# A change to a kernel

A Trainium2 kernel in raw Bass. Each change is traced through the code before it is run; then its result is given, and at the end why.

## The inputs

From the reference program:

~~~python
kernel_name = 'mk_sandwich_d2_jaxref_r8_4a3301'
~~~

The reference program's inputs, by name, type and shape:

~~~text
L0_attn_x: float32 [2, 1024, 128]
L0_attn_Wq: float32 [512, 128]
L0_attn_Wk: float32 [512, 128]
L0_attn_Wv: float32 [1024, 128]
L0_ffn_gate_w: float32 [8, 128]
L0_ffn_w1: float32 [8, 128, 128]
L0_ffn_b1: float32 [8, 128]
L0_ffn_w2: float32 [8, 128, 128]
L0_ffn_b2: float32 [8, 128]
L0_ffn_w3: float32 [8, 128, 128]
L0_ffn_b3: float32 [8, 128]
L0_ffn_sw1: float32 [256, 128]
L0_ffn_sw2: float32 [256, 128]
L0_ffn_sw3: float32 [128, 256]
L1_attn_Wq: float32 [128, 128]
L1_attn_bq: float32 [128]
L1_attn_Wk: float32 [128, 128]
L1_attn_bk: float32 [128]
L1_attn_Wv: float32 [128, 128]
L1_attn_bv: float32 [128]
L1_attn_Wo: float32 [128, 128]
L1_attn_bo: float32 [128]
L1_ffn_wqkv: float32 [2, 128, 1536]
L1_ffn_q_scale: float32 [2, 64]
L1_ffn_k_scale: float32 [2, 64]
L1_ffn_wo: float32 [2, 512, 128]
L1_ffn_ln_g: float32 [2, 128]
L1_ffn_ln_b: float32 [2, 128]
L1_ffn_w1: float32 [2, 128, 682]
L1_ffn_b1: float32 [2, 682]
L1_ffn_w2: float32 [2, 341, 128]
L1_ffn_b2: float32 [2, 128]
~~~

## The kernel

This version passes the check below. Parts that the changes do not touch are left out, as marked.

~~~python
from contextlib import ExitStack
import concourse.bass as bass
from concourse import mybir
F32 = mybir.dt.float32
BF16 = mybir.dt.bfloat16
U32 = mybir.dt.uint32
ALU = mybir.AluOpType
ACT = mybir.ActivationFunctionType
AX_X = mybir.AxisListType.X
P = 128
D = 128
BATCH, SEQ = 2, 1024
TOK = BATCH * SEQ
TILES = TOK // P
QT = SEQ // P
CH = 512
NCH = TOK // CH
# ... lines 18 to 20 left out
PAIRS = H0 // 2
E0, HE, I0 = 8, 128, 256
H1, HD1 = 16, 8
GROUPS = H1 // 4
STRIP = 32
DEPTH, H2, HD2, WIN = 2, 8, 64, 64
INNER = H2 * HD2
QK = 8.0
HID = int(D * 4 * 2 / 3)
ARENA = 15360
NPB = 4
class Chain:
    def __init__(self, eng, sem, base=0):
        self.eng, self.sem, self.base, self.n = eng, sem, base, 0
# ... lines 35 to 39 left out
    def step(self, ins):
        self.link(ins)
        self.settle()
def build(nc, a, out, UNTIL=4):
    with ExitStack() as ctx:
        def sb(name, shape, dt=F32):
            return ctx.enter_context(nc.sbuf_tensor(name, shape, dt))
        def sem(name):
            return ctx.enter_context(nc.semaphore(name))
        x_sb = sb("x_sb", [P, TILES, D])
        xn = sb("xn", [P, TILES, D])
        xT = sb("xT", [P, TOK])
        yT = sb("yT", [P, TOK])
        ident = sb("ident", [P, P])
# ... lines 54 to 58 left out
        ps = ctx.enter_context(nc.psum_tensor("ps", [P, 8, CH], F32))
        q_st = sb("q_st", [P, SEQ])
        k_st = sb("k_st", [P, SEQ])
        v_st = sb("v_st", [P, QT, 256])
        probs = sb("probs", [P, NPB, SEQ])
        probsT = sb("probsT", [P, 2, QT, CH])
        negmax = sb("negmax", [P, 2 * STRIP])
        rowsum = sb("rowsum", [P, 2 * STRIP])
        rrow = sb("rrow", [P, 2 * STRIP])
# ... lines 68 to 75 stand in the diff
        def carve(at, *shape):
            n = 1
            for x in shape:
                n *= x
            v = arena[:, at:at + n]
            if len(shape) > 1:
                names = "abcd"[:len(shape)]
                v = v.rearrange(f"p ({' '.join(names)}) -> p {' '.join(names)}",
                                **{c: x for c, x in zip(names[1:], shape[1:])})
            return v, at + n
        fnat, at = carve(0, 30, P)
        gnat = sb("gnat", [STRIP, P])
        fT, at = carve(at, E0 + 1, 3, P)
        swT, at = carve(at, 6, P)
# ... lines 90 to 92 left out
        sel_f, at = carve(at, E0, 2, P)
        sel_f = sel_f[0:STRIP]
        sel, at = carve(at, (E0 + 1) * P)
# ... lines 96 to 101 left out
        e_sel = work2[0:STRIP, 2304:2560].bitcast(BF16).rearrange("p (s n c) -> p s n c", s=2, n=2)
        ws = probsT[:, :, :, :].rearrange("p a k c -> p (a k) c")
        e_xs, e_mask, e_h, e_t3, e_t = (ws[:, 2 * i:2 * i + 2, :] for i in range(5))
        e_sg, e_sh = ws[:, 10:12, :], ws[:, 12:14, :]
        gw = probs[:, 0, :].rearrange("p (n t e) -> p n t e", t=TILES, e=E0)
# ... lines 107 to 127 stand in the diff
        M1 = [(0, P), (P, P), (2 * P, HID - 2 * P)]
        SUB = P // WIN
        w4qkv = work2[:, :].rearrange("p (l n) -> p l n", l=DEPTH)
        w4o = w0v[:, 0:4, :].rearrange("p s c -> p (s c)").rearrange("p (l n c) -> p l n c", l=DEPTH, c=P)
        b4 = sb("b4", [P, DEPTH, 9])
# ... lines 133 to 135 left out
        rot_c, at = carve(0, TILES, 2, HD2)
        rot_s, at = carve(at, TILES, 2, HD2)
        base_c, at = carve(at, QT, 2, HD2)
        base_s, at = carve(at, QT, 2, HD2)
        mask_f, at = carve(at, 2, P)
        hT, at = carve(at, WIN + TOK)
        l_qkv, at = carve(at, 3 * INNER)
        l_o, at = carve(at, 4, P)
        l_up, at = carve(at, 2 * HID)
        l_down, at = carve(at, 3, P)
        w4up, at = carve(at, DEPTH, 2 * HID)
        w4down, at = carve(at, DEPTH, 3, P)
        qk_scale, at = carve(at, DEPTH, 2, HD2)
        hq, at = carve(at, 2, P)
        hv, at = carve(at, 2, P + WIN)
# ... lines 151 to 174 left out
        s_ld_c = sem("s_ld_c")
        s_ld_z = sem("s_ld_z")
# ... lines 177 to 182 left out
        s_xT = sem("s_xT")
# ... lines 184 to 230 left out
        s_e_x3 = sem("s_e_x3")
        s_e_h = sem("s_e_h")
        s_e_t3 = sem("s_e_t3")
# ... lines 234 to 248 stand in the diff
        s_c_negmax = sem("s_c_negmax")
        s_c_exp = sem("s_c_exp")
        s_c_transA = sem("s_c_transA")
        s_c_transB = sem("s_c_transB")
        s_c_evA = sem("s_c_evA")
        s_c_evB = sem("s_c_evB")
        s_c_pv = sem("s_c_pv")
        s_c_o = sem("s_c_o")
        s_c_rr = sem("s_c_rr")
        s_c_rrp = sem("s_c_rrp")
        s_c_rT = sem("s_c_rT")
        s_c_bc = sem("s_c_bc")
        s_c_oT = sem("s_c_oT")
        s_c_bp = sem("s_c_bp")
        s_c_by = sem("s_c_by")
# ... lines 264 to 306 left out
        s_f_a = sem("s_f_a")
        s_f_ge = sem("s_f_ge")
        s_f_u = sem("s_f_u")
# ... lines 310 to 315 stand in the diff
            for b in range(BATCH):
                sp.dma_start(x_sb[:, b * QT:(b + 1) * QT, :],
                             a["L0_attn_x"][b].rearrange("(t p) d -> p t d", p=P)).then_inc(s_ld_x, 16)
            sp.dma_start(ident[:, :], a["c_ident"]).then_inc(s_ld_w0, 16)
            sp.dma_start(wnat[:, 0:4, :], a["L0_attn_Wq"].rearrange("(n p) d -> p n d", p=P)).then_inc(s_ld_w0, 16)
            sp.dma_start(wnat[:, 4:8, :], a["L0_attn_Wk"].rearrange("(n p) d -> p n d", p=P)).then_inc(s_ld_w0, 16)
            sp.dma_start(wnat[:, 8:16, :], a["L0_attn_Wv"].rearrange("(n p) d -> p n d", p=P)).then_inc(s_ld_w0, 16)
            for i, w in enumerate(("L0_ffn_w1", "L0_ffn_w2", "L0_ffn_w3")):
                sp.dma_start(fnat[:, 8 * i:8 * i + 8, :], a[w].rearrange("e h d -> h e d")).then_inc(s_ld_f, 16)
            sp.dma_start(fnat[:, 24:26, :], a["L0_ffn_sw1"].rearrange("(n p) d -> p n d", p=P)).then_inc(s_ld_f, 16)
            sp.dma_start(fnat[:, 26:28, :], a["L0_ffn_sw2"].rearrange("(n p) d -> p n d", p=P)).then_inc(s_ld_f, 16)
            sp.dma_start(fnat[:, 28:30, :], a["L0_ffn_sw3"].rearrange("d (n i) -> d n i", n=2)).then_inc(s_ld_f, 16)
            for i, w in enumerate(("L0_ffn_gate_w", "L0_ffn_b1", "L0_ffn_b2", "L0_ffn_b3")):
# ... lines 329 to 336 stand in the diff
            sp.dma_start(b3o[:, :], a["L1_attn_bo"].rearrange("(d o) -> d o", o=1)).then_inc(s_ld_c, 16)
            sp.wait_ge(s_ld_z, 1)
            for j in range(4):
# ... lines 340 to 352 stand in the diff
            sp.dma_start(mask_f, a["c_mask"]).then_inc(s_ld_r, 16)
            sp.dma_start(w4up[:, :, :], a["L1_ffn_w1"].rearrange("l d n -> d l n")).then_inc(s_ld_d, 16)
            for l in range(DEPTH):
                for m, (r, n) in enumerate(M1):
                    sp.dma_start(w4down[0:n, l, m, :], a["L1_ffn_w2"][l, r:r + n, :]).then_inc(s_ld_d, 16)
                    for part in range(2):
                        sp.dma_start(b4[0:n, l, 3 * part + m:3 * part + m + 1],
                                     a["L1_ffn_b1"][l, HID * part + r:HID * part + r + n]
                                     .rearrange("(d o) -> d o", o=1)).then_inc(s_ld_d, 16)
                for m, w in enumerate(("L1_ffn_b2", "L1_ffn_ln_g", "L1_ffn_ln_b")):
                    sp.dma_start(b4[:, l, 6 + m:7 + m], a[w][l].rearrange("(d o) -> d o", o=1)).then_inc(s_ld_d, 16)
                for m, w in enumerate(("L1_ffn_q_scale", "L1_ffn_k_scale")):
                    sp.dma_start(qk_scale[:, l, m, :], a[w][l].partition_broadcast(P)).then_inc(s_ld_d, 16)
            sp.wait_ge(s_res, UNTIL)
            for b in range(BATCH):
                sp.dma_start(out[b].rearrange("(t p) d -> p t d", p=P),
                             x_sb[:, b * QT:(b + 1) * QT, :]).then_inc(s_out, 16)
            sp.wait_ge(s_out, 16 * BATCH)
# ... lines 371 to 382 left out
        def _(pe):
# ... lines 384 to 423 left out
            def a_proj_v(b, m):
                pe.wait_ge(s_a_q, m)
                for half, done in ((0, s_a_projv0), (1, s_a_projv1)):
                    if half:
                        pe.wait_ge(s_a_k, m)
                    for i in range(4):
                        kt = 4 * half + i
# ... lines 431 to 439 left out
            with pe.Fori(0, PAIRS) as p:
                for b in range(BATCH):
                    n0 = 2 * NU * p + NU * b
                    m = 2 * p + b
                    def scores(u):
                        r, qt = R0 * (u // QT), u % QT
                        if u == 0:
                            pe.wait_ge(s_a_q, m + 1)
                            pe.wait_ge(s_a_k, m + 1)
                            pe.wait_ge(s_a_v0, m + 1)
                        elif u == 1:
                            pe.wait_ge(s_a_v1, m + 1)
                        else:
                            pe.wait_ge(s_a_exp, n0 + u - 1)
                        for n in range(2):
                            ins = pe.matmul(ps[:, 2 * (u % 2) + n, :], q_st[r:r + R0, qt * P:(qt + 1) * P],
                                            k_st[r:r + R0, n * CH:(n + 1) * CH], start=True, stop=True)
                        ins.then_inc(s_a_scores, 1)
# ... lines 458 to 572 left out
                    if k >= 1:
                        down(k - 1)
                down(2 * NCH - 1)
# ... lines 576 to 629 stand in the diff
                        pe.wait_ge(s_c_evA, n0 + u + 1)
                        for kt in range(min(4, qt + 1)):
                            ins = pe.transpose(ps[:, 4, kt * P:(kt + 1) * P],
# ... lines 633 to 692 stand in the diff
            with pe.Fori(0, DEPTH) as l:
                T0 = TILES * l
                def proj_qk(t, par):
# ... lines 696 to 704 left out
                def step(t, par):
# ... lines 706 to 817 left out
        def _(dve):
            ch = Chain(dve, s_dve)
# ... lines 820 to 835 left out
            def norm_out(k):
# ... lines 837 to 841 left out
                for t in range(TILES):
                    ch.link(dve.tensor_scalar(xn[:, t, :], ps[:, t // 4, (t % 4) * P:(t % 4 + 1) * P],
                                              mv[:, t, 0:1], rstd[:, t:t + 1], ALU.subtract, ALU.mult))
# ... lines 845 to 854 stand in the diff
            dve.sem_inc(s_a_oadd, 1)
            dve.wait_ge(s_ld_x, 16 * BATCH)
            norm_in(0)
            for g, dst in enumerate((w0q[:, 0:4, :], w0k[:, 0:4, :], w0v[:, 0:2, :], w0v[:, 2:4, :])):
                dve.wait_ge(s_w0p, g + 1)
                ch.link(dve.tensor_copy(dst, ps[:, 4 + g, :].rearrange("p (n c) -> p n c", n=dst.shape[1])))
            ch.settle()
# ... lines 862 to 884 left out
            dve.memset(yT[:, :], 0.0).then_inc(s_a_ozero, 1)
            def a_evac_k(m):
                dve.wait_ge(s_a_projk, m)
                dve.tensor_copy(k_st[:, :].rearrange("p (n c) -> p n c", n=2), ps[:, 2:4, :]).then_inc(s_a_k, 1)
# ... lines 889 to 895 left out
            with dve.Fori(0, PAIRS) as p:
                for b in range(BATCH):
# ... lines 898 to 904 left out
                    def rrecip(u):
                        dve.wait_ge(s_a_exp, n0 + u + 1)
                        dve.reciprocal(rrow[:, u:u + 1], rowsum[:, u:u + 1]).then_inc(s_a_rrow, 1)
# ... lines 908 to 966 left out
            dve.sem_inc(s_G, 1)
# ... lines 968 to 977 left out
            with dve.Fori(0, E0 // 2) as i:
# ... lines 979 to 987 left out
                for k in range(2 * NCH):
# ... lines 989 to 999 left out
                    dve.scalar_tensor_tensor(out=e_t[:, k % 2, :], in0=ps[:, 7, :], scalar=e_b[:, s, 1:2],
                                             in1=e_t3[:, k % 2, :], op0=ALU.add, op1=ALU.mult)\
# ... lines 1002 to 1004 left out
                    if k == NCH + 1:
                        e_weights(0, 2 * i + 2, s_e_wA)
            norm_out(1)
# ... lines 1008 to 1031 stand in the diff
                        dve.wait_ge(s_c_scores, n0 + u + 1)
                        if u >= 2:
                            dve.wait_ge(s_c_exp, n0 + u - 1)
                        dve.sem_inc(s_c_go, 1)
                        s2 = ps[:, 2 * (u % 2):2 * (u % 2) + 2, :].rearrange("p n c -> p (n c)")[:, 0:w]
                        dve.tensor_tensor_reduce(c_sb[:, u % 2, 0:w], s2, c_T[:, j, SEQ - w:SEQ], 1.0, -3.0e38,
                                                 ALU.add, ALU.max, cmax[:, u:u + 1]).then_inc(s_c_bias, 1)
                        dve.wait_ge(s_c_bias, n0 + u + 1)
                        dve.tensor_scalar(negmax[:, u:u + 1], cmax[:, u:u + 1], -1.0, None, ALU.mult)\
                           .then_inc(s_c_negmax, 1)
                    def copy_out(u):
                        j, qt = u % 4, u // 4
                        if qt >= 4:
                            dve.wait_ge(s_c_transB, h0 + u - CU // 2 + 1)
                            dve.tensor_copy(c_pT[:, qt % 2, j, 4:qt + 1, :],
                                            ps[:, 5, 0:(qt - 3) * P].rearrange("p (k c) -> p k c", c=P))\
                               .then_inc(s_c_evB, 1)
                    for u in range(CU):
# ... lines 1050 to 1063 stand in the diff
            ch.link(dve.tensor_copy(ident_b[:, :], ident[:, :]))
            ch.link(dve.memset(hT[:, :], 0.0))
            ch.link(dve.memset(d_kT[:, :, :, :], 0.0))
            dve.wait_ge(s_ld_r, 16 * 3)
            ch.link(dve.tensor_copy(mask_b, mask_f[:, 1:2, :].to_broadcast([P, TILES, P])))
            ch.settle()
# ... lines 1070 to 1073 left out
            dve.wait_ge(s_xT, NCH * 4)
            dve.sem_inc(s_d_init, 1)
            PER_LAYER = 42
            with dve.Fori(0, DEPTH) as l:
# ... lines 1078 to 1102 left out
                dve.sem_inc(s_d_wst, 1)
# ... lines 1104 to 1130 left out
                def step(t, par):
                    n = T0 + t
                    if exists(t, 2):
                        rotate(t + 2, par)
                    if exists(t, -1):
                        dve.wait_ge(s_d_pt, n)
                        dve.tensor_copy(d_pT[:, :, :].rearrange("p h c -> p (h c)"),
                                        ps[:, 4:6, :].rearrange("p n c -> p (n c)")).then_inc(s_d_pT, 1)
                    if exists(t, 0):
                        dve.wait_ge(s_d_s, n + 1)
                        dve.tensor_reduce(d_nm[:, par, :], ps[:, 6:8, :].rearrange("p n (h c) -> p (n h) c", c=P),
                                          AX_X, ALU.max).then_inc(s_d_nm, 1)
                        dve.wait_ge(s_d_nm, n + 1)
                        dve.tensor_scalar(d_nm8[:, par, :], d_nm[:, par, :], -QK, None, ALU.mult)\
                           .then_inc(s_d_nm8, 1)
                    if exists(t, -2):
                        dve.wait_ge(s_d_w, n - 1)
                        z = xT[:, bass.ds((t - 2) * P, P)]
                        dve.tensor_tensor(z, ps[:, 3, 0:P], z, ALU.add).then_inc(s_d_z, 1)
                    if exists(t, 3):
                        copy_hq(t + 3, 1 - par)
                    if exists(t, 1):
                        copy_hv(t + 1, 1 - par)
                    if exists(t, 0):
                        dve.wait_ge(s_d_e, n + 1)
                        dve.reciprocal(d_rr[:, par, :], d_sum[:, par, :]).then_inc(s_d_rr, 1)
# ... lines 1157 to 1202 left out
        def _(act):
# ... lines 1204 to 1223 left out
            with act.Fori(0, PAIRS) as p:
                for b in range(BATCH):
                    n0 = 2 * NU * p + NU * b
                    m = 2 * p + b
                    def soft(u):
                        act.wait_ge(s_a_negmax, n0 + u + 1)
                        if u >= NPB:
                            act.wait_ge(s_a_trans, 2 * (n0 + u - NPB) + 2)
                        s2 = ps[:, 2 * (u % 2):2 * (u % 2) + 2, :].rearrange("p n c -> p (n c)")
                        act.activation(probs[:, u % NPB, :], s2, ACT.Exp, bias=negmax[:, u:u + 1],
                                       accum_out=rowsum[:, u:u + 1]).then_inc(s_a_exp, 1)
# ... lines 1235 to 1250 left out
            act.activation(gw[:, 1], gw[:, 0], ACT.Exp).then_inc(s_gexp, 1)
            for k in range(2 * NCH):
# ... lines 1253 to 1258 left out
                if k >= 3 and k % 2 == 1:
                    c = k // 2 - 1
                    act.wait_ge(s_sh_z, c + 1)
                    act.copy(yT[:, c * CH:(c + 1) * CH], ps[:, 4 + c % 2, :]).then_inc(s_sh_y, 1)
            act.wait_ge(s_sh_z, NCH)
            act.copy(yT[:, (NCH - 1) * CH:NCH * CH], ps[:, 4 + (NCH - 1) % 2, :]).then_inc(s_sh_y, 1)
            for g in range(NCH):
                act.wait_ge(s_gTp, g + 1)
                act.copy(gT[:, g * CH:(g + 1) * CH], ps[0:STRIP, 6 + g % 2, :]).then_inc(s_gT, 1)
            with act.Fori(0, E0 // 2) as i:
                n0 = 2 * NCH * i
                def mask(k):
# ... lines 1271 to 1273 left out
                    act.copy(e_mask[:, k % 2, :], ps[:, 2, :]).then_inc(s_e_mask, 1)
                mask(0)
                for k in range(2 * NCH):
# ... lines 1277 to 1279 left out
                    act.activation(e_h[:, k % 2, :], ps[:, 3 + k % 2, :], ACT.Silu,
                                   bias=e_b[:, k // NCH, 0:1]).then_inc(s_e_h, 1)
            norm_out(1)
# ... lines 1283 to 1299 stand in the diff
                    m = 2 * g + b
                    h0 = CU // 2 * m
                    def soft(u):
                        qt = u // 4
                        w = (qt + 1) * P
                        act.wait_ge(s_c_negmax, n0 + u + 1)
                        if u >= NPB:
                            v = u - NPB
                            if v // 4 >= 4:
# ... lines 1309 to 1316 stand in the diff
                        act.wait_ge(s_c_transA, n0 + u + 1)
# ... lines 1318 to 1340 stand in the diff
                               bias=bias_y[:, 0:1]).then_inc(s_c_yc, 1)
            act.wait_ge(s_c_yc, NCH)
            act.sem_inc(s_y[2], 1)
            norm_out(2)
            norm_in(3)
            with act.Fori(0, DEPTH) as l:
# ... lines 1347 to 1351 left out
                def step(t, par):
                    n = T0 + t
                    if exists(t, 0):
                        act.wait_ge(s_d_qkt, n + 1)
                        act.copy(d_qT, ps[:, 4, :].rearrange("p (m c) -> p m c", m=4)).then_inc(s_d_qT, 1)
                        act.copy(d_kT[:, par, :, :], ps[:, 5, :].rearrange("p (m c) -> p m c", m=4))\
                           .then_inc(s_d_kT, 1)
                    if exists(t, 2):
                        square(t + 2, par)
                    if exists(t, 0):
                        act.wait_ge(s_d_vp, n + 1)
                        act.copy(d_va[:, par, :], ps[:, 2, :])
                        act.copy(d_vs[:, par, :], ps[:, 3, :]).then_inc(s_d_v, 1)
                        act.wait_ge(s_d_nm8, n + 1)
                        for h in range(H2):
                            ins = act.activation(d_p[:, par, h, :], ps[:, 6 + h // 4, (h % 4) * P:(h % 4 + 1) * P],
                                                 ACT.Exp, bias=d_nm8[:, par, h:h + 1], scale=QK,
                                                 accum_out=d_sum[:, par, h:h + 1])
                        ins.then_inc(s_d_e, 1)
                    if exists(t, -1):
                        act.wait_ge(s_d_o, n)
                        act.copy(d_o[:, 1 - par, :, :], ps[:, 2, :].rearrange("p (m c) -> p m c", m=4))\
                           .then_inc(s_d_oT, 1)
# ... lines 1375 to 1378 left out
                act.activation(sd[:, :], mv[:, :, 1], ACT.Sqrt, bias=eps_c[:, 0:1]).then_inc(s_f_sd, 1)
                for g in range(NCH):
                    act.wait_ge(s_f_xp, NCH * l + g + 1)
                    act.activation(yT[:, g * CH:(g + 1) * CH], ps[:, 4 + g, :], ACT.Identity,
                                   bias=l_b[:, 8:9], scale=l_b[:, 7:8]).then_inc(s_f_yT, 1)
                for c in range(NCH):
                    for m, (r, n) in enumerate(M1):
# ... lines 1386 to 1389 left out
                        act.activation(gbuf[0:n, c % 2, m, :], ps[0:n, m, :], ACT.Gelu,
                                       bias=l_b[0:n, 3 + m:4 + m]).then_inc(s_f_ge, 1)
            norm_out(3)
        @block.gpsimd
        def _(pool):
# ... lines 1395 to 1405 left out
            pool.sem_inc(s_e_y, 2)
            pool.wait_ge(s_sh_y, NCH)
            with pool.Fori(0, E0 // 2) as i:
                for k in range(2 * NCH):
                    c = k % NCH
                    y = yT[:, c * CH:(c + 1) * CH]
                    pool.wait_ge(s_e_t, 2 * NCH * i + k + 1)
                    pool.wait_ge(s_e_y, 2 * NCH * i + k + 2)
# ... lines 1414 to 1433 stand in the diff
                def unit_norm(t, par):
                    n = T0 + t
                    kq = d_kq[par]
                    pool.wait_ge(s_d_m, n + 1)
                    pool.tensor_tensor(kq, d_mA[:, par, :], d_mB[:, par, :], ALU.add).then_inc(s_d_add, 1)
# ... lines 1439 to 1445 left out
                def step(t, par):
                    if exists(t, 2):
                        unit_norm(t + 2, par)
                    if exists(t, 0):
                        v = d_p[:, par, :, :]
                        pool.wait_ge(s_d_rr, T0 + t + 1)
                        pool.tensor_tensor(v, v, d_rr[:, par, :].unsqueeze(2).to_broadcast([P, H2, P]), ALU.mult)\
                            .then_inc(s_d_p, 1)
# ... lines 1454 to 1456 left out
def _constants():
    import numpy as np
    f = np.float32
    c = {"c_ident": np.eye(128, dtype=f)}
    e, part, r = np.meshgrid(np.arange(E0), np.arange(2), np.arange(STRIP), indexing="ij")
    pick = np.where(part == 0, (r < 24) & (r % 8 == e), r == 24 + e).astype(f)
    c["c_sel"] = np.ascontiguousarray(np.broadcast_to(pick.transpose(2, 0, 1)[..., None], (STRIP, E0, 2, P)))
    c["c_iota8"] = np.ascontiguousarray(np.broadcast_to(np.arange(E0, dtype=f), (P, TILES, E0)))
# ... lines 1465 to 1471 stand in the diff
    pos = np.arange(SEQ, dtype=f)
    angle = pos[:, None] * (f(1.0) / np.power(f(10000.0), half / f(HD2)))[None, :]
    base = (half + f(0.4 * HD2)) / f(1.4 * HD2)
    scale = np.power(base[None, :], ((pos - SEQ // 2) / f(WIN // 2))[:, None])
    cos, sin = np.cos(angle), np.sin(angle)
    both = lambda u, v: np.concatenate([u, v], axis=1)
# ... lines 1478 to 1484 left out
_INS = [
# ... lines 1486 to 1496 left out
    "L0_ffn_b1",
    "L0_ffn_b2",
    "L0_ffn_b3",
# ... lines 1500 to 1510 stand in the diff
    "L1_ffn_w2",
    "L1_ffn_b1",
    "L1_ffn_b2",
# ... lines 1514 to 1532 left out
~~~

## The check

Each version is built for the chip and then run in the instruction-level simulator with its race detector on. The run must end, and the outputs must be finite and agree with the reference within bounds. A version can fail by a data race, a semaphore race, a deadlock, NaN or inf, wrong values, a read of memory that it has not written, or a refusal by the build. The simulator fills memory that was never written with NaN and refuses most reads of bytes that still belong to an earlier tile. The race detector takes semaphore waits and drains, with what follows from them, as order. Queue order serves between TensorE's matmuls and transposes, except in the row-tile case below; on another engine it does not order a compute instruction's write after an earlier compute instruction's read, whatever the distance. It also counts as data races, when nothing orders them, two engines on one PSUM bank and 32-partition quadrant, reads included; two matmuls from different row tiles of one tiling mode into one bank and quadrant; and two Pool instructions in which different Q7 cores both read or both write the same 16 partitions, the cores being counted from each operand's start partition. A wait on an engine's compute instruction covers its earlier compute instructions. Most reads of SBUF or PSUM bytes last written under another tensor's name are refused, padding included.

## Change 1, to the kernel above

~~~diff
--- before.py
+++ after.py
@@ -68,8 +68,8 @@
         wq_st = sb("wq_st", [P, P])
         wk_st = sb("wk_st", [P, P])
         wv_st = sb("wv_st", [P, 256])
-        w0q = sb("w0q", [P, PAIRS + 1, P])
-        w0k = sb("w0k", [P, PAIRS + 1, P])
+        w0qk = sb("w0qk", [P, 2, PAIRS + 1, P])
+        w0q, w0k = w0qk[:, 0, :, :], w0qk[:, 1, :, :]
         w0v = sb("w0v", [P, PAIRS + 1, 256])
         wnat = probsT[:, 0, :, :].rearrange("p k (n c) -> p (k n) c", c=P)[:, 0:16, :]
         arena = sb("arena", [P, ARENA])
@@ -107,21 +107,27 @@
         gmax = sb("gmax", [P, TILES])
         gsum = sb("gsum", [P, TILES])
         top_i = sb("top_i", [P, TILES, E0], U32)
-        nat3 = sb("nat3", [P, 3, P])
-        w3 = sb("w3", [P, GROUPS + 1, 3, P])
+        nat3 = sb("nat3", [P, 4, P])
+        b3n = sb("b3n", [P, 3])
         w3o = sb("w3o", [P, GROUPS, P])
-        b3 = sb("b3", [P, GROUPS + 1, 3])
         b3o = sb("b3o", [P, 1])
-        c_w = sb("c_w", [P, 3, P])
-        c_b = sb("c_b", [P, 3])
         bias_y = sb("bias_y", [P, 1])
-        slopes = sb("slopes", [P, H1])
+        slopes = sb("slopes", [P, H1 + 4])
         rel = sb("rel", [P, SEQ])
         sel_q = sb("sel_q", [STRIP, QT, P])
+        v_nat = sb("v_nat", [P, TILES, P])
+        scr = nc.dram_tensor("c_parts", (2, 3, BATCH, P, SEQ), BF16, kind="Internal").ap()
+        c_qs = [q_st[:, :].bitcast(BF16).rearrange("p (c n) -> p c n", c=2),
+                yT[:, 0:SEQ].bitcast(BF16).rearrange("p (c n) -> p c n", c=2)]
+        c_ks = [k_st[:, :].bitcast(BF16).rearrange("p (c n) -> p c n", c=2),
+                yT[:, SEQ:TOK].bitcast(BF16).rearrange("p (c n) -> p c n", c=2)]
+        c_v = v_st[:, :, :].rearrange("p a b -> p (a b)").rearrange("p (b k c) -> p b k c", b=2, k=QT)
         c_sb, at = carve(0, 2, SEQ)
         c_T, at = carve(at, 4, SEQ)
-        oT, at = carve(at, GROUPS, TOK)
-        c_o, at = carve(at, 1, SEQ)
+        c_part = arena[:, at:at + 6 * SEQ].bitcast(BF16).rearrange("p (w b n c) -> p w b n c", w=2, b=2, n=3)
+        oT0, at = carve(at, GROUPS, SEQ)
+        oT1, at = carve(at, GROUPS + 1, SEQ)
+        c_o = w0qk[:, :, :, :].rearrange("p a b c -> p (a b c)")[:, 0:SEQ]
         c_rT = sb("c_rT", [STRIP, P])
         cmax = sb("cmax", [P, STRIP])
         c_pT = probsT[:, :, :, :].rearrange("p a k c -> p a (k c)").rearrange("p a (j k q) -> p a j k q", j=4, k=QT)
@@ -234,15 +240,19 @@
         s_e_x2 = sem("s_e_x2")
         s_e_t = sem("s_e_t")
         s_e_y = sem("s_e_y")
-        s_c_wst = sem("s_c_wst")
-        s_c_pad = sem("s_c_pad")
         s_c_go = sem("s_c_go")
-        s_c_projq = sem("s_c_projq")
-        s_c_projk = sem("s_c_projk")
+        s_c_proj = sem("s_c_proj")
+        s_c_qe = sem("s_c_qe")
+        s_c_ke = sem("s_c_ke")
+        s_c_kr = sem("s_c_kr")
+        s_c_pq = sem("s_c_pq")
+        s_c_pk = sem("s_c_pk")
+        s_c_scr = sem("s_c_scr")
+        s_c_st = [sem(f"s_c_st{b}") for b in range(BATCH)]
         s_c_projv = sem("s_c_projv")
-        s_c_q = sem("s_c_q")
-        s_c_k = sem("s_c_k")
         s_c_v = sem("s_c_v")
+        s_c_vz = sem("s_c_vz")
+        s_c_vst = sem("s_c_vst")
         s_c_T = sem("s_c_T")
         s_c_scores = sem("s_c_scores")
         s_c_bias = sem("s_c_bias")
@@ -310,6 +320,8 @@
         s_f_y = sem("s_f_y")
         s_f_z = sem("s_f_z")
         s_d_init = sem("s_d_init")
+        STACK = 16 * 24
+        CU = 4 * QT
         block = ctx.enter_context(nc.Block())
         @block.sync
         def _(sp):
@@ -329,8 +341,10 @@
                 sp.dma_start(gnat[8 * i:8 * i + 8, :], a[w]).then_inc(s_ld_f, 16)
             sp.dma_start(sel_f[:, :, :, :], a["c_sel"]).then_inc(s_ld_f, 16)
             sp.dma_start(iota8[:, :, :], a["c_iota8"]).then_inc(s_ld_f, 16)
-            for i, w in enumerate(("L1_attn_Wq", "L1_attn_Wk", "L1_attn_Wv")):
+            for i, w in enumerate(("L1_attn_Wq", "L1_attn_Wk", "L1_attn_Wv", "L1_attn_Wo")):
                 sp.dma_start(nat3[:, i, :], a[w]).then_inc(s_ld_c, 16)
+            for i, w in enumerate(("L1_attn_bq", "L1_attn_bk", "L1_attn_bv")):
+                sp.dma_start(b3n[:, i:i + 1], a[w].rearrange("(d o) -> d o", o=1)).then_inc(s_ld_c, 16)
             sp.dma_start(slopes[:, :], a["c_slopes"]).then_inc(s_ld_c, 16)
             sp.dma_start(rel[:, :], a["c_rel"]).then_inc(s_ld_c, 16)
             sp.dma_start(sel_q[:, :, :], a["c_selq"]).then_inc(s_ld_c, 16)
@@ -340,13 +354,32 @@
                 r = STRIP * j
                 sp.dma_start(w3o[r:r + HD1, :, :],
                              a["L1_attn_Wo"].rearrange("(g j e) o -> j e g o", j=4, e=HD1)[j]).then_inc(s_ld_c, 16)
-                for i, w in enumerate(("L1_attn_bq", "L1_attn_bk", "L1_attn_bv")):
-                    sp.dma_start(b3[r:r + HD1, 0:GROUPS, i],
-                                 a[w].rearrange("(g j e) -> j e g", j=4, e=HD1)[j],
-                                 allow_slow_non_contiguous=True).then_inc(s_ld_c, 16)
             sp.wait_ge(s_y[1], 1)
             sp.dma_start(w4qkv[:, :, :], a["L1_ffn_wqkv"].rearrange("l d n -> d l n")).then_inc(s_ld_d, 16)
             sp.dma_start(w4o, a["L1_ffn_wo"].rearrange("l (n p) d -> p l n d", p=P)).then_inc(s_ld_d, 16)
+            def c_stack(g, b):
+                for j in range(4):
+                    head = bass.ds((4 * g + j) * HD1, HD1)
+                    for part, times in enumerate((3, 3, 2)):
+                        r = 64 * (j % 2) + 24 * part
+                        sp.dma_start(c_qs[b][r:r + HD1 * times, j // 2, :],
+                                     scr[0, part, b, head, :].unsqueeze(0).to_broadcast([times, HD1, SEQ]))\
+                          .then_inc(s_c_st[b], 16)
+                        sp.dma_start(c_ks[b][r:r + HD1 * times, j // 2, :], scr[1, 0:times, b, head, :])\
+                          .then_inc(s_c_st[b], 16)
+            for b in range(BATCH):
+                for w, whole in ((0, s_c_pq), (1, s_c_pk)):
+                    sp.wait_ge(whole, b + 1)
+                    sp.dma_start(scr[w, :, b, :, :].rearrange("n p c -> p n c"), c_part[:, w, b, :, :])\
+                      .then_inc(s_c_scr, 16)
+                sp.wait_ge(s_c_scr, 32 * (b + 1))
+                c_stack(0, b)
+            with sp.Fori(0, GROUPS - 1) as g:
+                for b in range(BATCH):
+                    sp.wait_ge(s_c_scores, 8 * QT * g + 4 * QT * (b + 1))
+                    sp.sem_inc(s_c_go, 1)
+                    c_stack(g + 1, b)
+            sp.sem_inc(s_c_st[0], STACK)
             sp.wait_ge(s_y[2], 1)
             sp.dma_start(base_c, a["c_rotc"].rearrange("(t p) n d -> p t n d", p=P)).then_inc(s_ld_r, 16)
             sp.dma_start(base_s, a["c_rots"].rearrange("(t p) n d -> p t n d", p=P)).then_inc(s_ld_r, 16)
@@ -576,54 +609,57 @@
             pe.wait_ge(s_y[1], 1)
             norm_out(1)
             norm_in(2)
-            def c_proj_q(b):
-                for n in range(2):
-                    ins = pe.matmul(ps[:, n, :], c_w[:, 0, :], xT[:, b * SEQ + n * CH:b * SEQ + (n + 1) * CH],
+            pe.wait_ge(s_xT, NCH * 3)
+            pe.wait_ge(s_ld_c, 16 * 15)
+            pe.matmul(ps[:, 4, 0:1], nat3[:, 3, :], b3n[:, 2:3], start=True, stop=True).then_inc(s_c_bp, 1)
+            for b in range(BATCH):
+                if b == 1:
+                    pe.wait_ge(s_c_by, 1)
+                for w in range(2):
+                    for n in range(2):
+                        ins = pe.matmul(ps[:, 4 * b + 2 * w + n, :], nat3[:, w, :],
+                                        xT[:, b * SEQ + n * CH:b * SEQ + (n + 1) * CH], start=True, stop=True)
+                    ins.then_inc(s_c_proj, 1)
+            pe.wait_ge(s_c_qe, 1)
+            pe.wait_ge(s_c_ke, 1)
+            for t in range(TILES):
+                ins = pe.matmul(ps[:, t // 4, (t % 4) * P:(t % 4 + 1) * P], xT[:, t * P:(t + 1) * P],
+                                nat3[:, 2, :], start=True, stop=True)
+            ins.then_inc(s_c_projv, 1)
+            pe.wait_ge(s_c_qe, 2)
+            pe.wait_ge(s_c_ke, 4)
+            pe.wait_ge(s_c_v, 1)
+            def c_scores(b, u):
+                r, c, qt = 64 * (u % 2), u % 4 // 2, u // 4
+                w = (qt + 1) * P
+                for n in range((w + CH - 1) // CH):
+                    e = min(w, (n + 1) * CH)
+                    ins = pe.matmul(ps[:, 2 * (u % 2) + n, 0:e - n * CH],
+                                    c_qs[b][r:r + 64, c, qt * P:(qt + 1) * P],
+                                    c_ks[b][r:r + 64, c, n * CH:e], start=True, stop=True)
+                ins.then_inc(s_c_scores, 1)
+            def c_turn_sums(f, b, h0):
+                pe.wait_ge(s_c_rr, f + 1)
+                pe.wait_ge(s_c_evB, h0 + 1)
+                pe.transpose(ps[0:STRIP, 5, 0:P], rrow[:, CU * (1 - b):CU * (2 - b)], ident[:, :])\
+                  .then_inc(s_c_rrp, 1)
+            def c_spread(f, half):
+                if half == 0:
+                    pe.wait_ge(s_c_rT, f + 1)
+                else:
+                    pe.wait_ge(s_c_oT, 2 * f + 1)
+                for i in range(4):
+                    ins = pe.matmul(ps[:, 5, i * P:(i + 1) * P], sel_q[:, 4 * half + i, :], c_rT[:, :],
                                     start=True, stop=True)
-                ins.then_inc(s_c_projq, 1)
-            def c_proj_k(b):
-                for n in range(2):
-                    ins = pe.matmul(ps[:, 2 + n, :], c_w[:, 1, :], xT[:, b * SEQ + n * CH:b * SEQ + (n + 1) * CH],
-                                    start=True, stop=True)
-                ins.then_inc(s_c_projk, 1)
-            def c_proj_v(b, m):
-                pe.wait_ge(s_c_q, m)
-                for kt in range(QT):
-                    t = b * QT + kt
-                    ins = pe.matmul(ps[:, kt // 4, (kt % 4) * P:(kt % 4 + 1) * P], xT[:, t * P:(t + 1) * P],
-                                    c_w[:, 2, :], start=True, stop=True)
-                ins.then_inc(s_c_projv, 1)
-            pe.wait_ge(s_xT, NCH * 3)
-            pe.wait_ge(s_c_wst, 1)
-            pe.wait_ge(s_ld_c, 16 * 23)
-            for g in range(GROUPS):
-                ins = pe.matmul(ps[:, 4, 0:1], w3o[:, g, :], b3[:, g, 2:3], start=(g == 0), stop=(g == GROUPS - 1))
-            ins.then_inc(s_c_bp, 1)
-            c_proj_q(0)
-            c_proj_k(0)
-            c_proj_v(0, 1)
-            pe.wait_ge(s_c_by, 1)
-            CU = 4 * QT
+                ins.then_inc(s_c_bc, 1)
+            pe.wait_ge(s_c_st[0], STACK)
+            c_scores(0, 0)
+            c_scores(0, 1)
             with pe.Fori(0, GROUPS) as g:
                 for b in range(BATCH):
                     n0 = 2 * CU * g + CU * b
                     m = 2 * g + b
                     h0 = CU // 2 * m
-                    def scores(u):
-                        r, qt = STRIP * (u % 4), u // 4
-                        if u == 0:
-                            pe.wait_ge(s_c_q, m + 1)
-                            pe.wait_ge(s_c_v, m + 1)
-                            pe.wait_ge(s_c_k, m + 1)
-                        if u >= 2:
-                            pe.wait_ge(s_c_bias, n0 + u - 1)
-                        w = (qt + 1) * P
-                        for n in range((w + CH - 1) // CH):
-                            e = min(w, (n + 1) * CH)
-                            ins = pe.matmul(ps[:, 2 * (u % 2) + n, 0:e - n * CH],
-                                            q_st[r:r + STRIP, qt * P:(qt + 1) * P],
-                                            k_st[r:r + STRIP, n * CH:e], start=True, stop=True)
-                        ins.then_inc(s_c_scores, 1)
                     def turn(u):
                         qt = u // 4
                         pe.wait_ge(s_c_exp, n0 + u + 1)
@@ -633,60 +669,63 @@
                                                probs[:, u % NPB, kt * P:(kt + 1) * P], ident[:, :])
                         ins.then_inc(s_c_transA, 1)
                         if qt >= 4:
+                            if u == CU // 2:
+                                pe.wait_ge(s_c_oT, 2 * m + 2)
                             pe.wait_ge(s_c_evB, h0 + u - CU // 2 + 1)
                             for kt in range(4, qt + 1):
                                 ins = pe.transpose(ps[:, 5, (kt - 4) * P:(kt - 3) * P],
                                                    probs[:, u % NPB, kt * P:(kt + 1) * P], ident[:, :])
                             ins.then_inc(s_c_transB, 1)
                     def weigh(qt):
+                        if qt == 0:
+                            pe.wait_ge(s_c_vst, m + 1)
                         pe.wait_ge(s_c_evA, n0 + 4 * qt + 5)
                         if qt >= 4:
                             pe.wait_ge(s_c_evB, h0 + 4 * (qt - 4) + 5)
                         pe.wait_ge(s_c_o, QT * m + qt + 1)
-                        if qt < 2:
-                            pe.wait_ge(s_c_oT, m + 1)
                         for kt in range(qt + 1):
                             for j in range(4):
                                 ins = pe.matmul(ps[STRIP * j:STRIP * j + STRIP, 6 + qt % 2, 0:P],
-                                                v_st[:, kt, STRIP * j:STRIP * j + STRIP],
+                                                c_v[:, b, kt, STRIP * j:STRIP * j + STRIP],
                                                 c_pT[:, qt % 2, j, kt, :], start=(kt == 0), stop=(kt == qt),
                                                 tile_position=(0, STRIP * j))
                         ins.then_inc(s_c_pv, 1)
                     for u in range(CU):
-                        scores(u)
+                        if u >= 2:
+                            pe.wait_ge(s_c_bias, n0 + u - 1)
+                            c_scores(b, u)
                         if u >= 3:
                             turn(u - 3)
+                        if u == 2:
+                            c_turn_sums(m, b, h0)
+                        if u == 4:
+                            c_spread(m, 0)
+                        if u == 6:
+                            c_spread(m, 1)
                         if u >= 7 and u % 4 == 3:
                             weigh((u - 7) // 4)
-                    if b == 1:
-                        pe.wait_ge(s_c_wst, g + 2)
+                    pe.wait_ge(s_c_st[1 - b], STACK * (g + 1 + b))
                     pe.wait_ge(s_c_bias, n0 + CU - 1)
-                    c_proj_q(1 - b)
+                    c_scores(1 - b, 0)
                     turn(CU - 3)
                     turn(CU - 2)
                     pe.wait_ge(s_c_bias, n0 + CU)
-                    c_proj_k(1 - b)
+                    c_scores(1 - b, 1)
                     turn(CU - 1)
                     weigh(QT - 1)
-                    pe.wait_ge(s_c_rr, m + 1)
-                    pe.wait_ge(s_c_evA, n0 + CU + 1)
-                    pe.transpose(ps[0:STRIP, 4, 0:P], rrow[:, 0:CU], ident[:, :]).then_inc(s_c_rrp, 1)
-                    c_proj_v(1 - b, m + 2)
-                    pe.wait_ge(s_c_rT, m + 1)
-                    pe.wait_ge(s_c_o, QT * (m + 1) + 2)
-                    for qt in range(QT):
-                        ins = pe.matmul(ps[:, 6 + qt // 4, (qt % 4) * P:(qt % 4 + 1) * P], sel_q[:, qt, :],
-                                        c_rT[:, :], start=True, stop=True)
-                    ins.then_inc(s_c_bc, 1)
-            pe.wait_ge(s_c_oT, 2 * GROUPS + 1)
+            m = 2 * GROUPS
+            c_turn_sums(m, 0, CU // 2 * m)
+            c_spread(m, 0)
+            c_spread(m, 1)
+            pe.wait_ge(s_c_oT, 4 * GROUPS + 2)
+            pe.wait_ge(s_c_o, QT * m + 2)
             for c in range(NCH):
                 for g in range(GROUPS):
-                    ins = pe.matmul(ps[:, 4 + c, :], w3o[:, g, :], oT[:, g, c * CH:(c + 1) * CH],
+                    o = (oT0[:, g, :], oT1[:, g + 1, :])[c // 2]
+                    ins = pe.matmul(ps[:, 4 + c, :], w3o[:, g, :], o[:, (c % 2) * CH:(c % 2 + 1) * CH],
                                     start=(g == 0), stop=(g == GROUPS - 1))
                 ins.then_inc(s_c_y, 1)
             pe.wait_ge(s_c_yc, NCH)
-            pe.wait_ge(s_c_v, 2 * GROUPS + 1)
-            pe.wait_ge(s_c_k, 2 * GROUPS + 1)
             norm_out(2)
             norm_in(3)
             pe.wait_ge(s_d_init, 1)
@@ -845,10 +884,8 @@
                 ch.settle()
                 dve.tensor_tensor(x_sb[:, :, :], x_sb[:, :, :], xn[:, :, :], ALU.add).then_inc(s_res, 1)
                 dve.wait_ge(s_res, k + 1)
-            dve.memset(w3[:, :, :, :], 0.0)
             dve.memset(w3o[:, :, :], 0.0)
-            dve.memset(b4[:, :, :], 0.0)
-            dve.memset(b3[:, :, :], 0.0).then_inc(s_ld_z, 1)
+            dve.memset(b4[:, :, :], 0.0).then_inc(s_ld_z, 1)
             dve.sem_inc(s_c_evB, 1)
             dve.memset(eps_c[:, :], EPS).then_inc(s_eps, 1)
             dve.sem_inc(s_a_evB, 1)
@@ -1008,24 +1045,40 @@
             norm_in(2)
             dve.wait_ge(s_c_bp, 1)
             dve.tensor_tensor(bias_y[:, :], ps[:, 4, 0:1], b3o[:, :], ALU.add).then_inc(s_c_by, 1)
-            def c_evac_q(m):
-                dve.wait_ge(s_c_projq, m)
-                dve.tensor_scalar(q_st[:, :].rearrange("p (n c) -> p n c", n=2), ps[:, 0:2, :], c_b[:, 0:1],
-                                  HD1 ** -0.5, ALU.add, ALU.mult).then_inc(s_c_q, 1)
-            c_evac_q(1)
-            CU = 4 * QT
-            dve.sem_inc(s_c_T, 1)
+            def c_tables(g):
+                for j in range(4):
+                    ins = dve.tensor_scalar(c_T[:, j, :], rel[:, :], slopes[:, bass.ds(4 * g + j, 1)], None, ALU.mult)
+                ins.then_inc(s_c_T, 1)
+            def c_recip(b):
+                dve.reciprocal(rrow[:, CU * (1 - b):CU * (2 - b)], rowsum[:, CU * (1 - b):CU * (2 - b)])\
+                   .then_inc(s_c_rr, 1)
+            def c_divide(f, b, g, half):
+                n = slice(half * CH, (half + 1) * CH)
+                o = oT0[:, g, n] if b else oT1[:, g, n]
+                dve.wait_ge(s_c_o, QT * f + 2)
+                dve.wait_ge(s_c_bc, 2 * f + half + 1)
+                dve.tensor_tensor(o, ps[:, 5, :], c_o[:, n], ALU.mult).then_inc(s_c_oT, 1)
+            for b in range(BATCH):
+                q = probs[:, 2 * b, :]
+                dve.wait_ge(s_c_proj, 2 * b + 1)
+                dve.tensor_scalar(q.rearrange("p (n c) -> p n c", n=2), ps[:, 4 * b:4 * b + 2, :], b3n[:, 0:1],
+                                  HD1 ** -0.5, ALU.add, ALU.mult).then_inc(s_c_qe, 1)
+                dve.wait_ge(s_c_qe, b + 1)
+                ch.step(dve.tensor_copy(c_part[:, 0, b, 0, :], q))
+                ch.step(dve.tensor_tensor(q, q, c_part[:, 0, b, 0, :], ALU.subtract))
+                ch.step(dve.tensor_copy(c_part[:, 0, b, 1, :], q))
+                dve.tensor_tensor(c_part[:, 0, b, 2, :], q, c_part[:, 0, b, 1, :], ALU.subtract).then_inc(s_c_pq, 1)
+                if b == 0:
+                    c_tables(0)
+            dve.memset(c_o, 0.0)
+            ch.step(dve.memset(rowsum[:, :], 1.0))
             with dve.Fori(0, GROUPS) as g:
                 for b in range(BATCH):
                     n0 = 2 * CU * g + CU * b
                     m = 2 * g + b
                     h0 = CU // 2 * m
                     if b == 0:
-                        for j in range(4):
-                            ins = dve.tensor_scalar(c_T[:, j, :], rel[:, :], slopes[:, bass.ds(4 * g + j, 1)], None,
-                                                    ALU.mult)
-                        ins.then_inc(s_c_T, 1)
-                        dve.wait_ge(s_c_T, g + 2)
+                        dve.wait_ge(s_c_T, g + 1)
                     def bias(u):
                         j, qt = u % 4, u // 4
                         w = (qt + 1) * P
@@ -1050,14 +1103,21 @@
                         bias(u)
                         if u >= 3:
                             copy_out(u - 3)
-                    c_evac_q(m + 2)
+                        if u == 1:
+                            dve.wait_ge(s_c_exp, n0 + 1)
+                            c_recip(b)
+                        if u == 5:
+                            c_divide(m, b, g, 0)
+                        if u == 7:
+                            c_divide(m, b, g, 1)
                     for u in range(CU - 3, CU):
                         copy_out(u)
-                    dve.wait_ge(s_c_exp, n0 + CU)
-                    dve.reciprocal(rrow[:, 0:CU], rowsum[:, 0:CU]).then_inc(s_c_rr, 1)
-                    dve.wait_ge(s_c_bc, m + 1)
-                    dve.tensor_tensor(oT[:, g, b * SEQ:(b + 1) * SEQ], ps[:, 6:8, :].rearrange("p n c -> p (n c)"),
-                                      c_o[:, 0, :], ALU.mult).then_inc(s_c_oT, 1)
+                    if b == 1:
+                        c_tables(g + 1)
+            dve.wait_ge(s_c_exp, 2 * GROUPS * CU)
+            c_recip(0)
+            c_divide(2 * GROUPS, 0, GROUPS, 0)
+            c_divide(2 * GROUPS, 0, GROUPS, 1)
             norm_out(2)
             norm_in(3)
             ch.link(dve.memset(half_c[:, :], -0.5))
@@ -1283,17 +1343,25 @@
             norm_in(2)
             act.sem_inc(s_c_evA, 1)
             act.sem_inc(s_c_o, 2)
-            def c_evac_k(m):
-                act.wait_ge(s_c_projk, m)
-                act.activation(k_st[:, :].rearrange("p (n c) -> p n c", n=2), ps[:, 2:4, :], ACT.Identity,
-                               bias=c_b[:, 1:2]).then_inc(s_c_k, 1)
-            def c_evac_v(m):
-                act.wait_ge(s_c_projv, m)
-                act.copy(v_st[:, :, 0:P].rearrange("p (n k) c -> p n k c", n=2),
-                         ps[:, 0:2, :].rearrange("p n (k c) -> p n k c", k=4)).then_inc(s_c_v, 1)
-            c_evac_k(1)
-            c_evac_v(1)
-            CU = 4 * QT
+            def c_key(b, part):
+                k = probs[:, 2 * b + 1, :]
+                if part == 0:
+                    act.wait_ge(s_c_proj, 2 * b + 2)
+                    act.activation(k.rearrange("p (n c) -> p n c", n=2), ps[:, 4 * b + 2:4 * b + 4, :], ACT.Identity,
+                                   bias=b3n[:, 1:2]).then_inc(s_c_ke, 1)
+                    act.wait_ge(s_c_ke, 3 * b + 1)
+                else:
+                    act.wait_ge(s_c_kr, 2 * b + 1)
+                act.copy(c_part[:, 1, b, part, :], k).then_inc(s_c_ke, 1)
+            def c_keep_sums(f):
+                act.wait_ge(s_c_rrp, f + 1)
+                act.copy(c_rT[:, :], ps[0:STRIP, 5, 0:P]).then_inc(s_c_rT, 1)
+            c_key(0, 0)
+            c_key(0, 1)
+            c_key(1, 0)
+            act.wait_ge(s_c_projv, 1)
+            act.copy(v_nat[:, :, :].rearrange("p (n k) c -> p n (k c)", n=4), ps[:, 0:4, :]).then_inc(s_c_v, 1)
+            c_key(1, 1)
             with act.Fori(0, GROUPS) as g:
                 for b in range(BATCH):
                     n0 = 2 * CU * g + CU * b
@@ -1309,8 +1377,8 @@
                                 act.wait_ge(s_c_transB, h0 + v - CU // 2 + 1)
                             else:
                                 act.wait_ge(s_c_transA, n0 + v + 1)
-                        act.activation(probs[:, u % NPB, 0:w], c_sb[:, u % 2, 0:w], ACT.Exp,
-                                       bias=negmax[:, u:u + 1], accum_out=rowsum[:, u:u + 1]).then_inc(s_c_exp, 1)
+                        act.activation(probs[:, u % NPB, 0:w], c_sb[:, u % 2, 0:w], ACT.Exp, bias=negmax[:, u:u + 1],
+                                       accum_out=rowsum[:, CU * b + u:CU * b + u + 1]).then_inc(s_c_exp, 1)
                     def copy_out(u):
                         j, qt = u % 4, u // 4
                         k = min(4, qt + 1)
@@ -1318,23 +1386,24 @@
                         act.copy(c_pT[:, qt % 2, j, 0:k, :],
                                  ps[:, 4, 0:k * P].rearrange("p (k c) -> p k c", c=P)).then_inc(s_c_evA, 1)
                     def out_tile(qt):
+                        if qt == 0:
+                            act.wait_ge(s_c_oT, 2 * m + 2)
                         act.wait_ge(s_c_pv, QT * m + qt + 1)
-                        act.copy(c_o[:, 0, qt * P:(qt + 1) * P], ps[:, 6 + qt % 2, 0:P]).then_inc(s_c_o, 1)
+                        act.copy(c_o[:, qt * P:(qt + 1) * P], ps[:, 6 + qt % 2, 0:P]).then_inc(s_c_o, 1)
                     for u in range(CU):
                         if u >= 3:
                             copy_out(u - 3)
                         if u >= 8 and u % 4 == 0:
                             out_tile((u - 8) // 4)
                         soft(u)
+                        if u == 3:
+                            c_keep_sums(m)
                     copy_out(CU - 3)
                     copy_out(CU - 2)
-                    c_evac_k(m + 2)
                     copy_out(CU - 1)
                     out_tile(QT - 2)
                     out_tile(QT - 1)
-                    act.wait_ge(s_c_rrp, m + 1)
-                    act.copy(c_rT[:, :], ps[0:STRIP, 4, 0:P]).then_inc(s_c_rT, 1)
-                    c_evac_v(m + 2)
+            c_keep_sums(2 * GROUPS)
             for c in range(NCH):
                 act.wait_ge(s_c_y, c + 1)
                 act.activation(yT[:, c * CH:(c + 1) * CH], ps[:, 4 + c, :], ACT.Identity,
@@ -1414,20 +1483,28 @@
                     pool.tensor_tensor(y, y, e_t[:, k % 2, :], ALU.add).then_inc(s_e_y, 1)
             pool.wait_ge(s_e_y, E0 * NCH + 2)
             pool.sem_inc(s_y[1], 1)
-            pool.sem_inc(s_c_oT, 1)
-            pool.wait_ge(s_ld_c, 16 * 23)
-            for i in range(3):
-                ins = pool.tensor_copy(w3[:, 0:GROUPS, i, :].rearrange("p g (j e) -> p g j e", e=STRIP)[:, :, :, 0:HD1],
-                                       nat3[:, i, :].rearrange("p (g j e) -> p g j e", j=4, e=HD1))
-            ins.then_inc(s_c_pad, 1)
-            pool.wait_ge(s_c_pad, 1)
-            def c_weights(g):
-                pool.tensor_copy(c_w[:, :, :], w3[:, g, :, :])
-                pool.tensor_copy(c_b[:, :], b3[:, g, :]).then_inc(s_c_wst, 1)
-            c_weights(0)
-            with pool.Fori(0, GROUPS) as g:
-                pool.wait_ge(s_c_scores, 8 * QT * g + 4 * QT + 1)
-                c_weights(g + 1)
+            pool.memset(v_st[:, :, :], 0.0).then_inc(s_c_vz, 1)
+            for b in range(BATCH):
+                k = probs[:, 2 * b + 1, :]
+                pool.wait_ge(s_c_ke, 3 * b + 2)
+                pool.tensor_tensor(k, k, c_part[:, 1, b, 0, :], ALU.subtract).then_inc(s_c_kr, 1)
+                pool.wait_ge(s_c_ke, 3 * b + 3)
+                pool.wait_ge(s_c_kr, 2 * b + 1)
+                pool.tensor_tensor(c_part[:, 1, b, 2, :], k, c_part[:, 1, b, 1, :], ALU.subtract).then_inc(s_c_kr, 1)
+                pool.wait_ge(s_c_kr, 2 * b + 2)
+                pool.sem_inc(s_c_pk, 1)
+            def c_values(g, b):
+                pool.tensor_copy(c_v[:, b, :, :].rearrange("p k (j e) -> p k j e", j=4)[:, :, :, 0:HD1],
+                                 v_nat[:, b * QT:(b + 1) * QT, bass.ds(4 * HD1 * g, 4 * HD1)]
+                                 .rearrange("p k (j e) -> p k j e", j=4)).then_inc(s_c_vst, 1)
+            pool.wait_ge(s_c_v, 1)
+            pool.wait_ge(s_c_vz, 1)
+            c_values(0, 0)
+            c_values(0, 1)
+            with pool.Fori(0, GROUPS - 1) as g:
+                for b in range(BATCH):
+                    pool.wait_ge(s_c_pv, 2 * QT * g + QT * (b + 1))
+                    c_values(g + 1, b)
             pool.wait_ge(s_d_init, 1)
             with pool.Fori(0, DEPTH) as l:
                 T0 = TILES * l
@@ -1465,7 +1542,7 @@
     p, k = np.arange(P)[:, None], np.arange(SEQ)[None, :] - (SEQ - P)
     c["c_rel"] = np.where(k <= p, k - p, -1e32).astype(f)
     c["c_slopes"] = np.ascontiguousarray(np.broadcast_to(
-        np.power(f(2.0 ** (-8.0 / H1)), np.arange(1, H1 + 1, dtype=f)), (P, H1))).astype(f)
+        np.power(f(2.0 ** (-8.0 / H1)), np.arange(1, H1 + 5, dtype=f)), (P, H1 + 4))).astype(f)
     r, q, s = np.meshgrid(np.arange(STRIP), np.arange(QT), np.arange(P), indexing="ij")
     c["c_selq"] = ((r // 4 == q) & (r % 4 == s // STRIP)).astype(f)
     half = np.arange(0, HD2, 2, dtype=f)
@@ -1500,11 +1577,11 @@
     "L1_attn_Wq",
     "L1_attn_Wk",
     "L1_attn_Wv",
-    "L1_attn_bo",
     "L1_attn_Wo",
     "L1_attn_bq",
     "L1_attn_bk",
     "L1_attn_bv",
+    "L1_attn_bo",
     "L1_ffn_wqkv",
     "L1_ffn_wo",
     "L1_ffn_w1",
~~~

### Trace

1. Hunks in order.
   - w0q and w0k become views of `w0qk`.
   - `nat3` gets a fourth slot. `b3n`, `v_nat`, DRAM `scr` and bf16 views `c_qs`/`c_ks` over q_st, k_st and yT are added. The arena gets `c_part` over the same floats as `oT0`/`oT1`, and `c_o` moves into w0qk.
   - New semaphores: s_c_proj, qe, ke, kr, pq, pk, scr, st[0..1], vz, vst.
   - SP: loads Wo and b3n, writes `scr`, and stacks heads with `c_stack`.
   - PE: whole projections first, 64-row bf16 scores, sums transposed and spread in bank 5 one turn later.
   - DVE: q split, `c_tables`, delayed `c_recip` and `c_divide`; the w3 and b3 memsets go.
   - ACT: k split, `v_nat`, `c_keep_sums`, rowsum halves.
   - Pool: v_st memset, k residues, `c_values`.
   - Constants: 20 slopes. The input list is reordered.

2. Load count. s_ld_c now receives 4 for nat3, 3 for b3n, 3 for slopes, rel and sel_q, 1 for b3o, and 4 for w3o, which makes 15. PE waits `16 * 15`, so that closes. `slopes` is [P, 20], and `c_tables(4)` reads columns 16 to 19, which are inside it.

3. Is the head stacking right? Parts take 24, 24 and 16 rows, 64 in all, at `64 * (j % 2)` and column `j // 2`. `c_scores` uses r = 64*(u%2) and c = u%4//2, which agrees. Q part 0 meets k parts 0 to 2, q part 1 meets 0 to 2, q part 2 meets 0 to 1. Row tile 0 writes banks 0 and 1, row tile 64 writes banks 2 and 3, so the two row tiles never share a bank; the Trainium skill's PSUM page names such sharing as a collision.

4. Projection banks. b=0 uses 0 to 3, b=1 uses 4 to 7. Bank 4 waits for s_c_by. V reuses 0 to 3 after qe 1 and ke 1. Scores wait for qe 2, ke 4 and v 1. ACT's ke order is 1, 2 (key 0,0), 3 (key 0,1), 4, 5 (key 1,0), 6 (key 1,1), so ke 4 is the b=1 evacuation. Pool waits 2, 3, 5 and 6, which match.

5. Does the delayed division deadlock in turn 0? DVE after bias(1) waits exp 1, then s_c_rr=1. PE at u=2 transposes, ACT after soft(3) sets rT=1, PE at u=4 gives bc=1, DVE at u=5 gives oT=1, PE at u=6 gives bc=2, DVE at u=7 gives oT=2. Bias(5) needs scores 6, issued at PE u=5 before the wait on oT. Each link moves. ACT's `out_tile(0)` waits oT 2 before overwriting c_o, and DVE zeroed c_o beforehand. rowsum was set to 1.0, so the dummy reciprocal is finite.

6. Arena overlap. `c_sb` is 0 to 2048, `c_T` 2048 to 6144. `c_part` starts at 6144 and holds 12288 bf16, or 6144 floats, ending at 12288. Each (w, b, n) part is 512 floats:
   - w=1, b=0, n=2 lies at 10240 to 10752;
   - w=1, b=1, n=0 at 10752 to 11264.

   `oT0` is 6144 to 10240; `oT1` is 10240 to 15360, exactly ARENA.

7. Who first writes oT? Turn m=0 has b=0 and g=0, so `o = oT0[:, g, n] if b else oT1[:, g, n]` picks oT1[:, 0]. Half 0 writes 10240 to 10752, and half 1 writes 10752 to 11264, which is c_part[w=1, b=1, n=0], the first part of batch 1's keys.

8. Who still reads that part? ACT writes it in c_key(1,0). Pool reads it in its first subtract, which sets kr 3; ACT's c_key(1,1) waits for kr 3, and DVE later waits for s_c_exp 1, so those two are ordered. The remaining reader is SP's `sp.dma_start(scr[w, :, b, :, :]..., c_part[:, w, b, :, :])` with w=1, b=1. It is issued after `c_stack(0, 0)`, once s_c_pk reaches 2.

9. Is that DMA read ordered before `c_divide(0, 0, 0, 1)`? Its completion shows in s_c_scr 64, which only SP waits for, and through that in s_c_st[1]. PE enters the loop after `pe.wait_ge(s_c_st[0], STACK)`, which covers only batch 0's scratch writes and stack. The first wait on s_c_st[1] is `pe.wait_ge(s_c_st[1 - b], STACK * (g + 1 + b))` after all 32 trips of turn 0. DVE at u=7 waits s_c_o 2 (preset by ACT's `sem_inc(s_c_o, 2)`) and s_c_bc 2, set by PE at u=6. PE waits up to there are on bias, exp, evA, evB, rr, rT and oT, none of which follows the second key DMA. Nor does Pool's later work: weigh(0) and its vst wait come at PE u=7, after bc 2, and vst does not wait for that DMA anyway.

   So DVE writes 10752 to 11264 while the DMA reading it has nothing ordering it. Half 0's bytes belong to b=0 and are covered by st[0].

10. Semaphore s_c_st[0]. STACK is 24 DMAs times 16, or 384. PE at g=2, b=1 waits for 1536, meant for stack(3,0). SP's last trip waits s_c_scores for 64*2 + 64 = 192, issues stack(3,1), then does `sp.sem_inc(s_c_st[0], STACK)`. Score 192 is signalled before PE reaches the 1536 wait, and SP has no wait on stack(3,0). The 384 can therefore stand in for its DMAs: a second fault, much later in the run. Earlier trips close, since stack(g+1, b) is issued only after the scores of (g, b), behind the preceding wait.

11. Remaining places. v_st is zeroed before `c_values`, and v_nat is complete under s_c_v. `c_values(g+1, b)` waits for QT products per turn, matching the last weigh of (g, b). The yT halves are stacked after s_c_pq 2, behind DVE's norm_out(1). ACT's final yT writes follow s_c_y, after PE's last scores. `nat3[:, 3]` holds Wo with the input row on partitions, so the bias product is right.

12. Weighing. Step 9 is an unordered DMA read and DVE write of the same arena bytes in the very first turn, present on every schedule to a detector that takes waits and drains, with what follows from them, as order. Step 10 is a semaphore race in the last trips and ranks after it. The forecast is a data race on the key parts of batch 1.

Verdict before the run: it fails with a data race (chance of passing: 4 in 100).

### Result

The version failed with a data race.

~~~text
RaceCondition: Single-core race (core 0)
WRITE(probs) without proper synchronization with prior op READ(probs) which is Pool instruction #60, but this WRITE is only synchronized with Pool instructions through #59.
Prior Instruction I-7853 :  PL TensorTensor wait:S[s_c_kr]>=3 out=[dt.bfloat16@arena_set+23552:[[30720, 128], [1, 1024]]] in=[dt.float32@probs_set+3072:[[4096, 128], [1, 1024]], dt.bfloat16@arena_set+22528:[[30720, 128], [1, 1024]]] op=AluOpType.subtract  update:S[s_c_kr]++1
Current Instruction I-6866 : ACT Activation wait:S[s_c_negmax]>=R[Activation_tmp_6863] out=[dt.float32@probs_set+3072:[[4096, 128], [1, 128]], dt.float32@rowsum_set+3:[[64, 128], [1, 1]]] in=[dt.float32@arena_set+1024:[[15360, 128], [1, 128]], dt.float32@negmax_set+3:[[64, 128], [1, 1]], 1, 0] func=ActivationFunctionType.Exp  update:S[s_c_exp]++1
~~~

## Trying a fix

The message sets ACT's `Exp` of turn 0, u = 3, writing `probs[:, 3, 0:128]`, against Pool #60, batch 1's last key subtract: it waits s_c_kr 3 and reads `probs[:, 3, :]`. ACT's last wait on that chain, in `c_key(1, 1)`, is for kr 3, Pool #59. DVE's negmax adds nothing, since nothing that DVE has waited for by then, directly or through PE and SP, follows kr 4. Placing `k = probs[:, 2 * b + 1, :]` in Exp's slots set it off. ACT needs kr 4 once, before its loop. The same slip, reuse before the last reader ends, is steps 9 and 7: `c_divide` overwrites batch 1's key part under SP's DMA and needs s_c_scr 64. Step 10's closing increment of s_c_st[0] must follow the four stacks' own 4 * 384.

~~~diff
--- before.py
+++ after.py
@@ -380,4 +380,5 @@
                     sp.sem_inc(s_c_go, 1)
                     c_stack(g + 1, b)
+            sp.wait_ge(s_c_st[0], STACK * GROUPS)
             sp.sem_inc(s_c_st[0], STACK)
             sp.wait_ge(s_y[2], 1)
@@ -1056,4 +1057,5 @@
                 n = slice(half * CH, (half + 1) * CH)
                 o = oT0[:, g, n] if b else oT1[:, g, n]
+                dve.wait_ge(s_c_scr, 64)
                 dve.wait_ge(s_c_o, QT * f + 2)
                 dve.wait_ge(s_c_bc, 2 * f + half + 1)
@@ -1363,4 +1365,5 @@
             act.copy(v_nat[:, :, :].rearrange("p (n k) c -> p n (k c)", n=4), ps[:, 0:4, :]).then_inc(s_c_v, 1)
             c_key(1, 1)
+            act.wait_ge(s_c_kr, 4)
             with act.Fori(0, GROUPS) as g:
                 for b in range(BATCH):
~~~

Pool reaches kr 4 from ke 6, already issued by ACT. The four scratch DMAs give exactly 64 and need nothing from DVE's loop. SP's new wait counts only its own 4 * 384, so the closing increment follows the counted ones. None of the three waits closes a cycle. The remaining risk is a fault that the first race hid, such as an aliasing with a left-out line or a value outside the bounds; the recounted turns, banks and sums show none. Chance of passing: 80 in 100.

The patched version passed the check.

The pass bears out the missing wait for kr 4, and the patch cures that race; it was not run on a chip. The waits for steps 9 and 10 were never tested alone. "must follow the four stacks' own 4 * 384" is too strong: following PE's wait for 1536 would also do. Half 0 of the first division now waits for batch 1's scratch writes, whose bytes it does not touch; half 1 alone needed that.

## Why change 1 failed

By the check's rule, a write needs a wait that covers another engine's earlier read. Before the change, keys went from PSUM straight to `k_st`, and Pool had no part in `probs` here. The Trainium skill's architecture overview calls unsynchronised concurrent access a real hazard, so a chip could get wrong key residues. PE's wait for 24 stacking DMAs probably makes the overlap rare (not run).

The trace in hindsight. The forecast of a data race was right in kind, but the run stopped at a different pair. Step 9 decided the forecast, on arena bytes between SP's DMA and DVE; the reported pair is Pool and ACT on `probs`.

Step 12's "a data race on the key parts of batch 1" is false for the reported fault: those bytes lie in the arena, and `soft(3)` comes before DVE's write of half 1 at u=7. Step 8 followed the key subtracts through `c_part` but did not ask about the `probs` slot that they also read. No step tested the softmax's reuse of it.

Steps 9 and 10 recount correctly from the printed lines, but no run reported either. The patched version closes both, the first with a wait for s_c_scr 64, the second by putting SP's closing increment after the counted ones. Its pass does not show that either would have been reported.

To carry over. When a change stages new intermediates in a buffer that a later loop recycles, list the last reader of each slot on every engine and find the wait that covers it before the loop's first write, in the first trips where slot-reuse waits are skipped.
